# A change to a kernel

A Trainium2 kernel in raw Bass. Each change is traced through the code before it is run; then its result is given, and at the end why.

## The inputs

From the reference program:

~~~python
kernel_name = 'mk_gnn_preln_d4_gnn_r16_56ef97'
~~~

The reference program's inputs, by name, type and shape:

~~~text
x: float32 [3125, 128]
src: int32 [100000]
dst: int32 [100000]
edge_weight: float32 [100000]
L0_gnn_W_msg: float32 [2, 256, 256]
L0_gnn_b_msg: float32 [2, 256]
L0_gnn_W_ih: float32 [2, 384, 256]
L0_gnn_W_hh: float32 [2, 384, 128]
L0_gnn_b_ih: float32 [2, 384]
L0_gnn_b_hh: float32 [2, 384]
L1_gnn_W: float32 [128, 128]
L1_gnn_b: float32 [128]
L2_gnn_W_src: float32 [128, 128]
L2_gnn_b_src: float32 [128]
L2_gnn_W_dst: float32 [128, 128]
L2_gnn_b_dst: float32 [128]
L2_gnn_W_v: float32 [128, 128]
L2_gnn_b_v: float32 [128]
L3_gnn_W1: float32 [128, 128]
L3_gnn_b1: float32 [128]
L3_gnn_W_self: float32 [128, 128]
L3_gnn_W_neigh: float32 [128, 128]
L3_gnn_b_sage: float32 [128]
L3_gnn_W2: float32 [128, 128]
L3_gnn_b2: float32 [128]
~~~

## The kernel

This version passes the check below. Parts that the changes do not touch are left out, as marked.

~~~python
import concourse.bass as bass
from concourse import mybir
from contextlib import ExitStack
N = 3125
E = 100000
P = 128
F = 128
NBR = -(-N // P)
NB = 28
NG = NB // 4
TAIL = N - (NBR - 1) * P
TILE = 128
CT = 4
CE = CT * TILE
NC = 196
R = 4
IT = NC // R
EB = 7
TR = EB * P
FULL = E // TILE
REST = E - FULL * TILE
BIG = 1e30
EPS = 1e-5
NONE = 4096
WIN = 256
NT = -(-E // TILE)
NW = NT // 2
NCH = 7
CW = 512
MC = NCH * CW
X0 = N
PADC = MC - 1
ORDER = [6, 0, 1, 2, 3, 4, 5]
AEV = [2, 1, 3, 4, 5, 6, 7]
GRP = [(b, min(4, NBR - b)) for b in range(0, NBR, 4)]
NQ = NCH * len(GRP)
NTL = NCH * NBR
PAYR = 8
ADJ = NBR * P * MC
def build(nc, a, out):
    f32, bf16, i32 = mybir.dt.float32, mybir.dt.bfloat16, mybir.dt.int32
    ALU, ACT, AX = mybir.AluOpType, mybir.ActivationFunctionType, mybir.AxisListType
    ctx = ExitStack()
    with ctx:
        def sb(name, shape, dt=f32):
            return ctx.enter_context(nc.sbuf_tensor(name, shape, dt))
        def sem(name):
            return ctx.enter_context(nc.semaphore(name))
        def dram(name, shape, dt=f32):
            return nc.dram_tensor(name, shape, dt).ap()
# ... lines 51 to 56 left out
        tab_sv = dram("tab_sv", (NBR * P, 2 * F))
# ... lines 58 to 62 left out
        X = sb("X", [P, NBR, F])
        AH = sb("AH", [P, NBR, 2 * F])
        A = AH[:, :, 0:F]
        H = AH[:, :, F:2 * F]
        V = sb("V", [P, NB, F])
        HTx = sb("HTx", [P, NB * P + 1])
        HT = HTx[:, 0:NB * P]
        AT = V[:, :, :].rearrange("p b c -> p (b c)")
        VT = sb("VT", [P, NB * P])
        NWB = 29
        WT = sb("WT", [P, NWB, P])
        WD = sb("WD", [P, 5, P])
        brow = sb("brow", [1, 512])
        bmcol = sb("bmcol", [P, 2, 2])
        US = sb("US", [P, 2, 2, 3 * P])
# ... lines 78 to 80 left out
        ident = sb("ident", [P, P])
# ... lines 82 to 84 left out
        src_e = sb("src_e", [P, TR])
# ... lines 86 to 96 left out
        nident = sb("nident", [P, P])
# ... lines 98 to 124 left out
        hd = sb("hd", [P, 4])
        hdj = sb("hdj", [P, NCH, 4])
        pay = sb("pay", [P, PAYR, 2, 2])
        place = sb("place", [P, PAYR, 2], i32)
        dup = sb("dup", [P, 2, 2])
        tri = sb("tri", [P, P])
        stage = sb("stage", [P, R, CT], i32)
        G = sb("G", [P, R, CT, 2 * F])
        mring = sb("mring", [P, R, CE], bf16)
        ST = sb("ST", [P, 2, CE])
        OSF = sb("OSF", [P, 2, CT, 2 * F])
        OS = OSF[:, :, :, 0:F]
        RB = sb("RB", [P, 2, CE + 1])
        D01 = sb("D01", [P, 2, 2 * CE])
        GZ = VT[:, 0:R * CE].rearrange("p (s k f) -> p s k f", s=R, f=F)
        HM = VT[:, R * CE:(R + 2) * CE].rearrange("p (s e) -> p s e", s=2)
        DN = HT[:, 0:2 * CE].rearrange("p (s e) -> p s e", s=2)
        sring = HT[:, 2 * CE:4 * CE].bitcast(bf16).rearrange("p (s e) -> p s e", s=R)
        M2 = sb("M2", [P, 2, 2, 512])
        Ee, NV = M2[:, 0, :, :], M2[:, 1, :, :]
# ... lines 145 to 149 left out
        WN = big[:, 0:NWB * P].rearrange("p (b c) -> p b c", c=P)
        EV = big[:, 0:2 * 4 * 256].rearrange("p (s k c) -> p s k c", s=2, c=256)
        TF = M2[:, :, :, :].rearrange("p a b c -> p (a b c)")[:, 0:EB * F].rearrange("p (b f) -> p b f", f=F)
        P_t = V[:, 0:EB, :]
        lead = V[:, EB:2 * EB, :]
        fbc = V[:, 2 * EB:3 * EB, :]
        S_t = V[:, 3 * EB:4 * EB, :]
        rows_i = big[:, 0:NB * TILE].rearrange("p (j e) -> p j e", e=TILE).bitcast(i32)
        junk, head_t = (OSF[:, :, :, :].rearrange("p a b c -> p (a b c)")[:, k * TR:(k + 1) * TR].rearrange("p (b e) -> p b e", e=TILE) for k in range(2))
        src_f, first_t = (D01[:, :, :].rearrange("p a b -> p (a b)")[:, k * TR:(k + 1) * TR].rearrange("p (b e) -> p b e", e=TILE) for k in range(2))
        halves = AH[:, :, :].bitcast(bf16)
        split1, split2 = halves[:, :, 0:F], halves[:, :, F:2 * F]
        off_f = big[:, 0:NT]
        spare = big[:, 784:784 + NT]
        wsp = big[:, 1568:1568 + 2 * NT].bitcast(bf16).rearrange("p (t c) -> p t c", c=4)
        eqs = big[:, 3136:3136 + 512].bitcast(bf16).rearrange("p (s k e) -> p s k e", s=2, k=2)
        eqt = big[:, 3648:3648 + 256].bitcast(bf16).rearrange("p (s k e) -> p s k e", s=2, k=2)
        adj = big[:, 0:4 * 2 * CW].rearrange("p (s c u) -> p s c u", s=4, u=2)
        resid = big[:, 0:NBR * F].rearrange("p (b f) -> p b f", f=F)
        m2 = M2[:, :, :, :].rearrange("p a b c -> p (a b c)")
        dst_t, prev_t, sel = m2[:, 0:784], m2[:, 784:784 + 785], m2[:, 1600:1600 + P]
        onehot = m2[:, 0:4 * CW].rearrange("p (k c) -> p k c", c=CW)
        d01 = D01[:, :, :].rearrange("p a b -> p (a b)")
        col_t, tmp_t = d01[:, 0:784], d01[:, 784:1568]
        xcol_i = ST[:, :, :].rearrange("p a b -> p (a b)")[:, 0:784].bitcast(i32)
        rb = RB[:, :, :].rearrange("p a b -> p (a b)")
        xcols, xrows = rb[:, 0:CW], rb[:, CW:2 * CW].rearrange("p (k f) -> p k f", f=F)
        osf = OSF[:, :, :, :].rearrange("p a b c -> p (a b c)").bitcast(bf16)
        ring = [osf[:, 0:2048], osf[:, 2048:4096], ST[:, :, :].rearrange("p a b -> p (a b)").bitcast(bf16),
                mring[:, :, :].rearrange("p a b -> p (a b)")]
        PS = ctx.enter_context(nc.psum_tensor("PS", [P, 8, 512], f32))
        cleared = sem("cleared")
# ... lines 182 to 208 left out
        mev = sem("mev")
        gr = sem("gr")
        gact = sem("gact")
        gdve = sem("gdve")
        osem = sem("osem")
        zsem = sem("zsem")
        turn = sem("turn")
        staged = sem("staged")
        gath = [sem(f"gath{h}") for h in range(R)]
        scaled = sem("scaled")
        xt = sem("xt")
        scan = sem("scan")
        back = sem("back")
        ev = sem("ev")
        odma = [sem(f"odma{q}") for q in range(2)]
        mld = [sem(f"mld{h}") for h in range(R)]
        ga = sem("ga")
        gv = sem("gv")
        ge = sem("ge")
        gx = sem("gx")
        gfront = sem("gfront")
        gback = sem("gback")
        hm = sem("hm")
        dif = sem("dif")
# ... lines 233 to 239 left out
        gstaged = sem("gstaged")
        ggath = [sem(f"ggath{h}") for h in range(R)]
        zeroed = sem("zeroed")
# ... lines 243 to 269 left out
        SUM = [0, 1, 2, 4]
        BQ, B2 = 0, 384
        adj_v = adj_d[0:ADJ, :].rearrange("(r c) u -> r c u", c=MC)
        def KB(g):
            return min(4, NBR - 4 * g)
        def fori(eng, p, body):
            if p == 0:
                body(0, True)
                with eng.Fori(1, IT) as i:
                    body(i, False)
            else:
                with eng.Fori(0, IT) as i:
                    body(i, False)
        @block.sync
        def _(sp):
# ... lines 285 to 307 left out
            for tile, name in ((dst_i, "dst"), (src_i, "src"), (w_t, "edge_weight")):
                nfull = FULL // P
                sp.dma_start(tile[:, 0:nfull, :], a[name][0:nfull * P * TILE].rearrange("(b p e) -> p b e", p=P, e=TILE)).then_inc(ld, 16)
                sp.dma_start(tile[0:FULL - nfull * P, nfull, :], a[name][nfull * P * TILE:FULL * TILE].rearrange("(p e) -> p e", e=TILE)).then_inc(ld, 16)
                sp.dma_start(tile[FULL - nfull * P:FULL - nfull * P + 1, nfull, 0:REST], a[name][FULL * TILE:E].rearrange("(o e) -> o e", o=1)).then_inc(ld, 16)
# ... lines 313 to 326 left out
            def adj_load(d, n):
                j, b = ORDER[n // NBR], n % NBR
                sp.dma_start(adj[:, n % 4, :, :], adj_v[b * P:(b + 1) * P, j * CW:(j + 1) * CW, :]).then_inc(tld[n % 4], 16)
            def cnt_load(q):
                j, (b0, nb) = ORDER[q // len(GRP)], GRP[q % len(GRP)]
                sp.dma_start(ring[q % 4][:, 0:nb * CW].rearrange("p (b c) -> p b c", c=CW), cnt_d[j, :, b0:b0 + nb, :]).then_inc(cld[q % 4], 16)
            def cnt_store(q):
                j, (b0, nb) = ORDER[q // len(GRP)], GRP[q % len(GRP)]
                sp.wait_ge(cvt, (q // len(GRP)) * NBR + b0 + nb)
                sp.dma_start(cnt_d[j, :, b0:b0 + nb, :], ring[q % 4][:, 0:nb * CW].rearrange("p (b c) -> p b c", c=CW)).then_inc(cnst[q % 4], 16)
# ... lines 337 to 350 left out
            def weight_pass():
                for n in range(NTL):
                    if n >= 4:
                        sp.wait_ge(tdone, n - 3)
                    adj_load(2, n)
            def count_pass(k):
                for c in range(4):
                    sp.wait_ge(cnst[c], 16 * len(range(c, NQ, 4)))
                for q in range(NQ):
                    sp.wait_ge(gdone, (k + 1) * NQ + max(0, q - 3))
                    cnt_load(q)
            def att_pass():
                sp.wait_ge(segst, 16)
                def load(h, c):
                    at = bass.ds(c * CE, CE)
                    sp.dma_start(GZ[:, h, :, :], run_d[at, :].rearrange("(k e) f -> e k f", e=TILE)).then_inc(gld[h], 16)
                    sp.dma_start(mring[:, h, :], cut_d[at].partition_broadcast(P)).then_inc(gld[h], 16)
                    sp.dma_start(sring[:, h, :], seg_d[at].partition_broadcast(P)).then_inc(gld[h], 16)
                def store(q, c):
                    sp.wait_ge(ev, c + 1)
                    sp.dma_start(frac_d[bass.ds(c * CE, CE), :].rearrange("(k e) f -> e k f", e=TILE), OSF[:, q, :, :]).then_inc(odma[q], 16)
                for h in range(R):
                    load(h, h)
                def body(i, first, last):
                    for h in range(R):
                        c = i * R + h
                        if not last:
                            sp.wait_ge(dif, c + 1)
                            load(h, c + R)
                        if not (first and h < 2):
                            store(h % 2, c - 2)
                body(0, True, False)
                with sp.Fori(1, IT - 1) as i:
                    body(i, False, False)
                body(IT - 1, False, True)
                for c in (NC - 2, NC - 1):
                    store(c % 2, c)
# ... lines 388 to 390 left out
            for g in range(NG):
                sp.wait_ge(mev, MEV_L2 + g + 1)
                sp.dma_start(tab_sv[g * 512:g * 512 + KB(g) * P, :].rearrange("(k p) f -> p k f", p=P), EV[:, g % 2, 0:KB(g), :]).then_inc(attst[g % 2], 16)
            sp.dma_start(tab_d[0:NBR * P, :].rearrange("(j p) f -> p j f", p=P), V[:, 0:NBR, :]).then_inc(tabst, 16)
            sp.wait_ge(zsc, 16 * NBR)
# ... lines 396 to 398 left out
            for b in range(nf):
                sp.dma_start(at_tiles[b * P:(b + 1) * P, :], TF[:, b, :]).then_inc(zt, 16)
            sp.dma_start(at_tiles[nf * P:NC * CT, :], TF[0:NC * CT - nf * P, nf, :]).then_inc(zt, 16)
            sp.wait_ge(zt, 16 * (nf + 1))
            att_pass()
# ... lines 404 to 410 left out
        def _(pool):
            pool.memset(ident[:, :], 0.0).then_inc(cst, 1)
            pool.memset(ones[:, :], 1.0).then_inc(cst, 1)
            pool.memset(nident[:, :], 0.0).then_inc(cst2, 1)
            pool.wait_ge(cst2, 1)
            pool.affine_select(out=nident[:, :], in_=nident[:, :], compare_op=ALU.not_equal, fill=-1.0, base=0,
# ... lines 417 to 425 left out
            pool.affine_select(out=tri[:, :], in_=tri[:, :], compare_op=ALU.is_gt, fill=0.0, base=0,
                               pattern=[[1, P]], channel_multiplier=-1).then_inc(cst2, 1)
            pool.iota(iota_c[:, :].bitcast(i32), pattern=[[1, CW]], base=0, channel_multiplier=0).then_inc(cst2, 1)
            pool.wait_ge(cst, 1)
            pool.affine_select(out=ident[:, :], in_=ident[:, :], compare_op=ALU.not_equal, fill=1.0, base=0,
                               pattern=[[-1, P]], channel_multiplier=1).then_inc(cst, 1)
            def rows_of(dest, table, idx, done):
                pool.indirect_dma_start(dest, None, table, bass.IndirectOffsetOnAxis(ap=idx, axis=0)).then_inc(done, 16)
            pool.wait_ge(dpad, 32)
            pool.wait_ge(cg, 1)
# ... lines 436 to 438 left out
            pool.wait_ge(setup, 102)
            pool.iota(spare.bitcast(i32), pattern=[[TILE, NT]], base=ADJ, channel_multiplier=1).then_inc(spr, 1)
            pool.wait_ge(maskst, 48)
            for j in range(NB):
                rows_of(wlast[:, j:j + 1], wsum_d, last_i[:, j:j + 1], wg)
            def scatter():
                pool.wait_ge(filled, 16 * NBR)
                for w in range(NW):
                    s = w % PAYR
                    pool.wait_ge(payd, w + 1)
                    for k in range(2):
                        t = 2 * w + k
                        pool.indirect_dma_start(adj_d, bass.IndirectOffsetOnAxis(ap=place[:, s, k:k + 1], axis=0), pay[:, s, k, :], None).then_inc(sct[s], 16)
            def att_pass():
                pool.wait_ge(mev, MEV_L2 + NG)
                for j in range(NBR):
                    pool.indirect_dma_start(run_d, bass.IndirectOffsetOnAxis(ap=head_i[:, j:j + 1], axis=0), V[:, j, :], None).then_inc(zsc, 16)
                pool.wait_ge(tabst, 16)
                for b in range(EB):
                    rows_of(TF[:, b, :], tab_d, tfirst_i[:, b:b + 1], tfg)
                for q in range(2):
                    pool.wait_ge(attst[q], 16 * ((NG + 1 - q) // 2))
                def body(i, first):
                    for h in range(R):
                        pool.wait_ge(gstaged, i * R + h + 1)
                        pool.sem_inc(turn, 1)
                        for k in range(CT):
                            rows_of(G[:, h, k, :], tab_sv, stage[:, h, k:k + 1], ggath[h])
                fori(pool, 1, body)
            scatter()
            pool.wait_ge(runz, 64)
            att_pass()
            for q in range(2):
                pool.wait_ge(odma[q], 16 * (NC // 2))
            for j in range(NBR):
                rows_of(AH[:, j, :], frac_d, last_i[:, j:j + 1], agg[j // 4])
        @block.tensor
        def _(pe):
            def turn4(bank, blocks):
                for k, b in enumerate(blocks):
                    last = nc.tensor.transpose(PS[:, bank, k * P:(k + 1) * P], b, ident[:, :])
                return last
            state = {"tr": 0}
            def turn_nodes(src):
                for g in range(NG):
                    turn_group(src, g)
            def turn_group(src, g):
                n = state["tr"]
                if n >= 2:
                    pe.wait_ge(tre, n - 1)
                turn4(4 + n % 2, [src(4 * g + k) for k in range(KB(g))]).then_inc(tr, 1)
                state["tr"] += 1
# ... lines 491 to 551 left out
            def merge_pass():
                def keys(w):
                    if w >= 2:
                        pe.wait_ge(eqd, w - 1)
                    for k in range(2):
                        t = 2 * w + k
                        last = nc.tensor.matmul(PS[:, w % 2, k * P:(k + 1) * P], off_f[:, t:t + 1].to_broadcast([P, P]), ident[:, :], start=True, stop=True)
                    last.then_inc(keyed, 1)
                def sums(w):
                    s = w % 2
                    pe.wait_ge(eqd, w + 1)
                    if w >= 2:
                        pe.wait_ge(payd, w - 1)
                    for k in range(2):
                        for m in range(2):
                            nc.tensor.matmul(PS[:, 2 + s, k * 4:(k + 1) * 4], eqs[:, s, m, k * P:(k + 1) * P], wsp[:, 2 * w + m, :], start=m == 0, stop=m == 1)
                    nc.tensor.matmul(PS[:, 2 + s, 8:9], eqt[:, s, 0, :], wsp[:, 2 * w, 3:4], start=True, stop=True)
                    nc.tensor.matmul(PS[:, 2 + s, 9:10], eqs[:, s, 0, P:2 * P], wsp[:, 2 * w, 3:4], start=True, stop=False)
                    nc.tensor.matmul(PS[:, 2 + s, 9:10], eqt[:, s, 1, :], wsp[:, 2 * w, 3:4], start=False, stop=True).then_inc(ddm, 1)
                pe.wait_ge(prep2, 2)
                keys(0)
                for w in range(NW):
                    if w + 1 < NW:
                        keys(w + 1)
                    sums(w)
            def dense_pass(d, tile, after):
                f = {"n": 0}
                def fold(bank, w):
                    f["n"] += 1
                    pe.wait_ge(xrd, d + 1)
                    pe.wait_ge(ohd, NCH * d + f["n"])
                    for k in range(4):
                        last = nc.tensor.matmul(PS[:, bank, 0:w], xrows[:, k, :], onehot[:, k, 0:w], start=False, stop=k == 3, skip_group_check=True)
                    last.then_inc(acc, 1)
# ... lines 586 to 601 left out
            def counts(d, take):
                def tile(ci, b, o):
                    q = ci * len(GRP) + b // 4
                    if d == 0:
                        pe.wait_ge(cvt, ci * NBR + b + 1)
                    elif b % 4 == 0:
                        pe.wait_ge(cld[q % 4], 16 * (take * len(range(q % 4, NQ, 4)) + q // 4 + 1))
                    rhs = ring[q % 4][:, (b % 4) * CW:(b % 4 + 1) * CW]
                    for k, h in enumerate((split1, split2, split3)):
                        last = nc.tensor.matmul(o, h[:, b, :], rhs, start=b == 0 and k == 0, stop=b == NBR - 1 and k == 2, skip_group_check=True)
                    if b == sum(GRP[b // 4]) - 1:
                        last.then_inc(gdone, 1)
                return tile
            def weights(ci, b, o):
                n = ci * NBR + b
                pe.wait_ge(tld[n % 4], 16 * (len(range(n % 4, NTL, 4)) + n // 4 + 1))
                last = nc.tensor.matmul(o, V[:, b, :], adj[:, n % 4, :, 0], start=b == 0, stop=b == NBR - 1, skip_group_check=True)
                last.then_inc(tdone, 1)
            def att_pass():
                pe.wait_ge(cst2, 2)
                def front(i, h, c, young):
                    q = h % 2
                    pe.wait_ge(ggath[h], 64 * i + 64)
                    pe.wait_ge(hm, c + 1)
                    if not young:
                        pe.wait_ge(gfront, GF * (c - 2) + 1)
                    for k in range(CT):
                        o = PS[:, q, k * P:(k + 1) * P]
                        nc.tensor.matmul(o, G[:, h, k, 0:F], ident[:, :], is_transpose=True, start=True, stop=False)
                        last = nc.tensor.matmul(o, GZ[:, h, k, :], HM[:, q, k * P:(k + 1) * P], start=False, stop=True)
                    last.then_inc(ga, 1)
                def values(h, c, young):
                    q = h % 2
                    if not young:
                        pe.wait_ge(gback, GB * (c - 2) + 1)
                    turn4(6 + q, [G[:, h, k, F:2 * F] for k in range(CT)]).then_inc(gv, 1)
                def turn_back(q, c, young):
                    pe.wait_ge(gback, GB * c + GB)
                    if not (young and q == 0):
                        pe.wait_ge(ev, c)
                    turn4(2, [ST[:, q, k * P:(k + 1) * P] for k in range(CT)])
                    turn4(3, [DN[:, q, k * P:(k + 1) * P] for k in range(CT)]).then_inc(back, 1)
                def body(i, first, final):
                    for h in range(R):
                        c, q = i * R + h, h % 2
                        if not (final and h == R - 1):
                            front(i + (h + 1) // R, (h + 1) % R, c + 1, first and h < 1)
                        pe.wait_ge(gfront, GF * c + 3)
                        if not (first and h < 2):
                            pe.wait_ge(gx, c - 1)
                        nc.tensor.matmul(PS[:, 4 + q, :], ident[:, :], RB[:, q, 0:CE], start=True, stop=False)
                        nc.tensor.matmul(PS[:, 4 + q, :], nident[:, :], RB[:, q, 1:CE + 1], start=False, stop=False)
                        nc.tensor.matmul(PS[:, 4 + q, :], identb[:, :], mring[:, h, :], start=False, stop=True).then_inc(dif, 1)
                        if not (final and h == R - 1):
                            values((h + 1) % R, c + 1, first and h < 1)
                        if not (first and h < 2):
                            turn_back(q, c - 2, first)
                front(0, 0, 0, True)
                values(0, 0, True)
                body(0, True, False)
                with pe.Fori(1, IT - 1) as i:
                    body(i, False, False)
                body(IT - 1, False, True)
                for c in (NC - 2, NC - 1):
                    turn_back(c % 2, c, False)
# ... lines 667 to 695 left out
            def product(groups, alternate=True):
                for g in range(NG):
                    if g == 0 or not alternate:
                        if st["mm"]:
                            pe.wait_ge(mev, st["mm"])
                    elif g >= 2:
                        pe.wait_ge(mev, st["mm"] - 1)
                    groups(g).then_inc(mm, 1)
                    st["mm"] += 1
            def xw(g):
                for k in range(KB(g)):
                    last = nc.tensor.matmul(PS[:, 6 + g % 2, k * P:(k + 1) * P], HT[:, g * 512 + k * P:g * 512 + (k + 1) * P], WD[:, 0, :], start=True, stop=True)
                return last
# ... lines 709 to 716 left out
            def qkv(g):
                for k in range(KB(g)):
                    nc.tensor.matmul(PS[:, k, 0:384], HT[:, g * 512 + k * P:g * 512 + (k + 1) * P], WT[:, 26:29, :], start=True, stop=False)
                    last = nc.tensor.matmul(PS[:, k, 0:384], ones[0:1, :], brow[0:1, BQ:BQ + 384], start=False, stop=True)
                return last
# ... lines 722 to 732 left out
            def scale(g):
                n = st["inv"]
                if n >= 2:
                    pe.wait_ge(scl, n - 1)
                for k in range(KB(g)):
                    b = 4 * g + k
                    last = nc.tensor.matmul(PS[:, n % 2, k * P:(k + 1) * P], invdeg[:, b:b + 1].to_broadcast([P, P]), ident[:, :], start=True, stop=True)
                last.then_inc(inv, 1)
                st["inv"] += 1
            dense_pass(3, counts(3, 1), scale)
            pe.wait_ge(scl, NG)
            def hidden(g):
                n = slice(g * 512, g * 512 + KB(g) * P)
                nc.tensor.matmul(PS[:, 6 + g % 2, 0:KB(g) * P], WD[:, 2, :], VT[:, n], start=True, stop=False)
                return nc.tensor.matmul(PS[:, 6 + g % 2, 0:KB(g) * P], WD[:, 3, :], AT[:, n], start=False, stop=True)
            product(hidden)
            pe.wait_ge(mev, st["mm"])
            def last_product(g):
                for k in range(KB(g)):
                    nc.tensor.matmul(PS[:, 6 + g % 2, k * P:(k + 1) * P], HT[:, g * 512 + k * P:g * 512 + (k + 1) * P], WD[:, 4, :], start=True, stop=False)
                    last = nc.tensor.matmul(PS[:, 6 + g % 2, k * P:(k + 1) * P], ones[0:1, :], brow[0:1, B2:B2 + P], start=False, stop=True)
                return last
            product(last_product)
        @block.scalar
        def _(act):
            state = {"tr": 0, "mm": 0, "gr": 0}
            def take(dests):
                for d in dests:
                    n = state["tr"]
                    act.wait_ge(tr, n + 1)
                    nc.scalar.activation(d, PS[:, 4 + n % 2, 0:d.free_size()], ACT.Copy).then_inc(tre, 1)
                    state["tr"] += 1
            def groups(t):
                return [t[:, g * 512:g * 512 + KB(g) * P] for g in range(NG)]
# ... lines 767 to 775 left out
            def ln_sqrt(n):
                act.wait_ge(lnv, n)
                nc.scalar.activation(rstd[:, 0:NBR], tmpn[:, 0:NBR], ACT.Sqrt).then_inc(lns, 1)
            def take_agg(d, cols, raw, after):
                raw()
                nc.scalar.activation(xcols[:, 0:NW], PS[:, 6, X0 - 6 * CW:X0 - 6 * CW + NW], ACT.Copy).then_inc(xev, 1)
                for n, ci in enumerate([1, 0, 2, 3, 4, 5, 6]):
                    j, bank = ORDER[ci], 6 if ci == 0 else 4 + ci % 2
                    act.wait_ge(acc, NCH * d + n + 1)
                    nc.scalar.activation(cols[:, j * CW:j * CW + KB(j) * P], PS[:, bank, 0:KB(j) * P], ACT.Copy).then_inc(aev, 1)
                    if ci == 0:
                        after(ORDER[0])
                    elif ci >= 2:
                        after(ORDER[ci - 1])
                after(ORDER[-1])
            def att_pass():
                def fifth(q, c, young):
                    act.wait_ge(ga, c + 1)
                    if not young:
                        act.wait_ge(gfront, GF * (c - 2) + GF)
                    nc.scalar.activation(Ee[:, q, :], PS[:, q, :], ACT.Copy, scale=0.2).then_inc(ge, 1)
                def take_out(q, c, k):
                    act.wait_ge(back, c + 1)
                    if k is not None:
                        act.wait_ge(odma[q], 16 * k)
                    for b, o in ((2, 0), (3, F)):
                        last = nc.scalar.activation(OSF[:, q, :, o:o + F], PS[:, b, :].rearrange("p (k f) -> p k f", f=F), ACT.Copy)
                    last.then_inc(ev, 1)
                def body(i, first, final):
                    for h in range(R):
                        c, q = i * R + h, h % 2
                        if not (final and h == R - 1):
                            fifth(1 - q, c + 1, first and h < 1)
                        act.wait_ge(dif, c + 1)
                        if not (first and h < 2):
                            act.wait_ge(gback, GB * (c - 2) + GB)
                        nc.scalar.activation(D01[:, q, 0:CE], PS[:, 4 + q, :], ACT.Exp)
                        act.wait_ge(gfront, GF * c + GF)
                        nc.scalar.activation(D01[:, q, CE:2 * CE], D01[:, q, CE:2 * CE], ACT.Exp).then_inc(gx, 1)
                        if first and h >= 2:
                            take_out(q, c - 2, None)
                        elif not first:
                            take_out(q, c - 2, i * 2 + h // 2 - 1)
                fifth(0, 0, True)
                body(0, True, False)
                with act.Fori(1, IT - 1) as i:
                    body(i, False, False)
                body(IT - 1, False, True)
                for c in (NC - 2, NC - 1):
                    take_out(c % 2, c, NC // 2 - 1)
            ln_sqrt(1)
            act.wait_ge(zeroed, 1)
            for b in range(NBR):
                act.dma_start(adj_d[b * P * MC:(b + 1) * P * MC, :].rearrange("(p k c) u -> p k (c u)", p=P, c=CW),
                              rb[:, 0:2 * CW].unsqueeze(1).to_broadcast([P, NCH, 2 * CW])).then_inc(filled, 16)
            for k in range(4):
                act.dma_start(run_z[:, k * 29:(k + 1) * 29, :], rb[:, 0:896].unsqueeze(1).to_broadcast([P, 29, 896])).then_inc(runz, 16)
            for r in range(2):
                take(groups(HT))
# ... lines 835 to 838 left out
                def gates(g):
                    state["gr"] += 1
                    act.wait_ge(gr, state["gr"])
                    if state["gr"] > 1:
                        act.wait_ge(gdve, 2 * (state["gr"] - 1))
                    n = slice(0, KB(g))
                    nc.scalar.activation(rgate.rearrange("p (k c) -> p k c", c=P)[:, n, :], PS[:, n, 0:128], ACT.Sigmoid)
                    nc.scalar.activation(omz.rearrange("p (k c) -> p k c", c=P)[:, n, :], PS[:, n, 128:256], ACT.Sigmoid, scale=-1.0).then_inc(gact, 1)
                    act.wait_ge(gdve, 2 * state["gr"] - 1)
                    nc.scalar.activation(tnh[:, 0:KB(g) * P], cand[:, 0:KB(g) * P], ACT.Tanh).then_inc(gact, 1)
                def raw():
                    if r == 0:
                        act.wait_ge(filled, 16 * NBR)
                        act.wait_ge(runz, 64)
                    act.wait_ge(gdone, NQ * r + len(GRP))
# ... lines 854 to 862 left out
            assert state["mm"] == MEV_L1
            take_agg(2, VT, lambda: act.wait_ge(tdone, NBR), lambda g: None)
            take([A[:, 4 * g:4 * g + KB(g), :] for g in range(NG)])
            ln_sqrt(3)
# ... lines 867 to 882 left out
            take([V[:, 4 * g:4 * g + KB(g), :] for g in range(NG)])
            take_agg(3, AT, lambda: act.wait_ge(gdone, 2 * NQ + len(GRP)), lambda g: None)
            for g in range(NG):
                act.wait_ge(mm, state["mm"] + 1)
# ... lines 887 to 893 left out
        def _(dve):
            chain = {"n": 0}
            def step(ins):
                chain["n"] += 1
                ins.then_inc(nstep, 1)
                dve.wait_ge(nstep, chain["n"])
# ... lines 900 to 903 left out
            v.memset(w_t[:, :, :], 0.0).then_inc(cleared, 2)
            step(v.memset(onesb[:, :], 1.0))
            step(v.memset(bmul[:, :], 1.0))
            step(v.memset(bgate[:, :, :], 0.0))
            step(v.memset(hd_i[:, :], -1))
            v.memset(X[:, NBR - 1:NBR, :], 0.0).then_inc(cleared, 2)
            v.memset(RB[:, :, :], 0.0).then_inc(zeroed, 1)
            step(v.memset(carry[:, 0:1], 0.0))
            step(v.memset(zero[:, :], 0.0))
            dve.wait_ge(cleared, 4)
            dve.wait_ge(ld, 16 * 11)
            v.tensor_copy(src_f, src_i[:, :, :]).then_inc(setup, 1)
            step(v.tensor_copy(dst_f[:, :, :], dst_i[:, :, :]))
# ... lines 917 to 920 left out
            pv = PS[:, :, :].rearrange("p b c -> p (b c)")
            v.tensor_copy(src_e[:, :], pv[:, 0:TR]).then_inc(setup, 3)
            step(v.tensor_copy(identb[:, :], ident[:, :]))
            dve.wait_ge(prevld, 16)
# ... lines 925 to 929 left out
            def bc(t):
                return t[:, 0:NBR].unsqueeze(2).to_broadcast([P, NBR, F])
            def layernorm(n):
                x, c, h = X[:, 0:NBR, :], A[:, 0:NBR, :], H[:, 0:NBR, :]
                step(v.tensor_reduce(mean[:, 0:NBR], x, AX.X, ALU.add))
                step(v.tensor_scalar(mean[:, 0:NBR], mean[:, 0:NBR], 1.0 / F, None, ALU.mult))
                step(v.tensor_tensor(c, x, bc(mean), ALU.subtract))
                step(v.tensor_tensor(h, c, c, ALU.mult))
                step(v.tensor_reduce(tmpn[:, 0:NBR], h, AX.X, ALU.add))
                v.tensor_scalar(tmpn[:, 0:NBR], tmpn[:, 0:NBR], 1.0 / F, EPS, ALU.mult, ALU.add).then_inc(lnv, 1)
                dve.wait_ge(lns, n)
                step(v.reciprocal(rstd[:, 0:NBR], rstd[:, 0:NBR]))
                v.scalar_tensor_tensor(h, c, 0.0, bc(rstd), ALU.max, ALU.mult).then_inc(h_ready, 1)
            layernorm(1)
            step(v.tensor_copy(nval[:, :], nval_i[:, :]))
# ... lines 945 to 950 left out
            step(v.scalar_tensor_tensor(head_t, first_t, 1.0, src_f, ALU.add, ALU.mult))
            v.tensor_scalar(head_t, head_t, -1.0, None, ALU.add).then_inc(segm, 1)
            dve.wait_ge(pst, 2)
            step(v.tensor_copy(w_e[:, :], pv[:, 1024:1024 + TR]))
# ... lines 955 to 982 left out
            step(v.tensor_copy(row[:, 1:NB * P + 1], pv[0:1, 0:NB * P]))
            v.tensor_tensor(degrow[:, :], row[:, 1:NB * P + 1], row[:, 0:NB * P], ALU.subtract).then_inc(setup, 1)
            dve.wait_ge(pst, 7)
            v.tensor_copy(deg[:, :], PS[:, 7, 0:NB]).then_inc(setup, 1)
# ... lines 987 to 1024 left out
            dve.wait_ge(spr, 1)
            step(v.tensor_copy(spare, spare.bitcast(i32)))
            v.tensor_tensor(spare, spare, off_f, ALU.subtract).then_inc(prep2, 1)
            def gathered():
                for g in range(NG):
                    dve.wait_ge(agg[g], 16 * KB(g))
            def stage_ahead(h, tile, done):
                v.tensor_scalar(stage[:, h, :], src_e[:, bass.ds(tile, CT)], 0.0, None, ALU.add).then_inc(done, 1)
            def merge_pass():
                def equal(w):
                    s = w % 2
                    dve.wait_ge(keyed, w + 1)
                    if w >= 2:
                        dve.wait_ge(ddm, w - 1)
                    for m in range(2):
                        key = off_f[:, 2 * w + m:2 * w + m + 1]
                        v.scalar_tensor_tensor(eqt[:, s, m, :], PS[:, s, m * P:(m + 1) * P], key, tri[:, :], ALU.is_equal, ALU.mult)
                        last = v.tensor_scalar(eqs[:, s, m, :], PS[:, s, 0:WIN], key, None, ALU.is_equal)
                    last.then_inc(eqd, 1)
                def payload(w):
                    s = w % PAYR
                    dve.wait_ge(ddm, w + 1)
                    if w >= PAYR:
                        dve.wait_ge(sct[s], 32 * (w // PAYR))
                    sums = PS[:, 2 + w % 2, 0:8].rearrange("p (k c) -> p k c", c=4)
                    v.scalar_tensor_tensor(dup[:, w % 2, :], PS[:, 2 + w % 2, 8:10], 1.0, spare[:, 2 * w:2 * w + 2], ALU.min, ALU.mult).then_inc(dupd, 1)
                    v.tensor_reduce(pay[:, s, :, 0], sums[:, :, 0:3], AX.X, ALU.add)
                    v.tensor_copy(pay[:, s, :, 1], sums[:, :, 3])
                    dve.wait_ge(dupd, w + 1)
                    v.tensor_tensor(place[:, s, :], dup[:, w % 2, :], off_f[:, 2 * w:2 * w + 2], ALU.add).then_inc(payd, 1)
                dve.wait_ge(prep2, 2)
                equal(0)
                for w in range(NW):
                    if w + 1 < NW:
                        equal(w + 1)
                    payload(w)
            def split(h, scratch):
                step(v.tensor_copy(split1, h))
                step(v.tensor_tensor(scratch, h, split1, ALU.subtract))
                step(v.tensor_copy(split2, scratch))
                step(v.tensor_tensor(split3[:, :, :], scratch, split2, ALU.subtract))
                dve.sem_inc(hsr, 1)
            def dense_pass(d, chunk, after):
                def hot(n, j):
                    if d or n:
                        dve.wait_ge(acc, NCH * d + n)
                    for k in range(4):
                        last = v.tensor_scalar(onehot[:, k, :], iota_c[:, :], hdj[:, j, k:k + 1], None, ALU.is_equal)
                    last.then_inc(ohd, 1)
# ... lines 1074 to 1088 left out
            def unzip(ci):
                for b in range(NBR):
                    n, q = ci * NBR + b, ci * len(GRP) + b // 4
                    dve.wait_ge(tld[n % 4], 16 * (n // 4 + 1))
                    if b % 4 == 0 and q >= 4:
                        dve.wait_ge(gdone, q - 3)
                        dve.wait_ge(cnst[q % 4], 16 * (q // 4))
                    pairs = adj[:, n % 4, :, :].rearrange("p c u -> p (c u)").bitcast(bf16).rearrange("p (c u) -> p c u", u=4)
                    v.tensor_copy(ring[q % 4][:, (b % 4) * CW:(b % 4 + 1) * CW], pairs[:, :, 3]).then_inc(cvt, 1)
            def att_pass():
                step(v.memset(ST[:, :, :], 0.0))
                step(v.memset(RB[:, :, :], 0.0))
                dve.wait_ge(tre, TRE_L2)
                dve.wait_ge(mm, MEV_L2 + NG)
                for h in range(R):
                    stage_ahead(h, h * CT, gstaged)
                v.memset(DN, 0.0).then_inc(dn0, 1)
                dve.wait_ge(dn0, 1)
                def heads(i, h, c):
                    dve.wait_ge(gld[h], 48 * i + 48)
                    v.tensor_tensor(HM[:, h % 2, :].rearrange("p (k e) -> p k e", e=TILE),
                                    sring[:, h, :].rearrange("p (k e) -> p k e", e=TILE),
                                    head_e[:, bass.ds(c * CT, CT)].unsqueeze(2).to_broadcast([P, CT, TILE]),
                                    ALU.is_equal).then_inc(hm, 1)
                def weighted(h, c):
                    q = h % 2
                    dve.wait_ge(gx, c + 1)
                    dve.wait_ge(gv, c + 1)
                    v.tensor_tensor(NV[:, q, :], D01[:, q, CE:2 * CE], PS[:, 6 + q, :], ALU.mult).then_inc(gback, 1)
                def denominator(h, c, young, chunk0, final):
                    q = h % 2
                    if not young:
                        dve.wait_ge(back, c - 1)
                    if not chunk0:
                        dve.wait_ge(gback, GB * c)
                    v.tensor_tensor_scan(DN[:, q, :], D01[:, q, 0:CE], D01[:, q, CE:2 * CE], DN[:, 1 - q, CE - 1:CE], ALU.mult, ALU.add).then_inc(gback, 1)
                    if not final:
                        stage_ahead(h, (c + R) * CT, gstaged)
                def numerator(h, c):
                    q = h % 2
                    dve.wait_ge(gback, GB * c + 1)
                    v.tensor_tensor_scan(ST[:, q, :], D01[:, q, 0:CE], NV[:, q, :], ST[:, 1 - q, CE - 1:CE], ALU.mult, ALU.add).then_inc(gback, 1)
                def body(i, first, final):
                    for h in range(R):
                        c, q, hb = i * R + h, h % 2, (h - 1) % R
                        has_back = not (first and h < 1)
                        dve.wait_ge(ge, c + 1)
                        v.tensor_tensor(Ee[:, q, :], PS[:, q, :], Ee[:, q, :], ALU.max).then_inc(gfront, 1)
                        v.tensor_copy(RB[:, q, 0:1], RB[:, 1 - q, CE:CE + 1]).then_inc(gfront, 1)
                        dve.wait_ge(gfront, GF * c + 2)
                        v.tensor_tensor_scan(RB[:, q, 1:CE + 1], mring[:, h, :], Ee[:, q, :], RB[:, q, 0:1], ALU.add, ALU.max).then_inc(gfront, 1)
                        if has_back:
                            weighted(hb, c - 1)
                        dve.wait_ge(gfront, GF * c + 3)
                        v.tensor_tensor(D01[:, q, CE:2 * CE], Ee[:, q, :], RB[:, q, 1:CE + 1], ALU.subtract).then_inc(gfront, 1)
                        if has_back:
                            denominator(hb, c - 1, first and h < 3, first and h < 2, final and h > 0)
                        if not (final and h >= 2):
                            heads(i + (h + 2) // R, (h + 2) % R, c + 2)
                        if has_back:
                            numerator(hb, c - 1)
                heads(0, 0, 0)
                heads(0, 1, 1)
                body(0, True, False)
                with dve.Fori(1, IT - 1) as i:
                    body(i, False, False)
                body(IT - 1, False, True)
                weighted((NC - 1) % R, NC - 1)
                denominator((NC - 1) % R, NC - 1, False, False, True)
                numerator((NC - 1) % R, NC - 1)
            st = {"gr": 0, "inv": 0}
            for r in range(2):
                dve.wait_ge(h_ready, r + 1)
                if r == 0:
                    dve.wait_ge(maskst, 48)
# ... lines 1164 to 1216 left out
            def scale(g):
                n = st["inv"]
                dve.wait_ge(inv, n + 1)
                dve.wait_ge(aev, NCH * 3 + AEV[ORDER.index(g)])
                c = slice(g * 512, g * 512 + KB(g) * P)
                v.tensor_tensor(AT[:, c], AT[:, c], PS[:, n % 2, 0:KB(g) * P], ALU.mult).then_inc(scl, 1)
                st["inv"] += 1
            dense_pass(3, lambda ci: None, scale)
            dve.wait_ge(mev, MEV_L1 + 4 * NG)
            v.tensor_tensor(X[:, r_, :], X[:, r_, :], H[:, r_, :], ALU.add).then_inc(osem, 1)
MEV_L1 = NG
MEV_L2 = NG
TRE_L1 = 8 + 6 * NG
TRE_L2 = 8 + 7 * NG
TRE_H1N = 8 + 9 * NG
GF, GB = 4, 3
_INS = ["x", "src", "dst", "edge_weight", "L0_gnn_W_msg", "L0_gnn_b_msg", "L0_gnn_W_ih", "L0_gnn_W_hh",
        "L0_gnn_b_ih", "L0_gnn_b_hh", "L1_gnn_W", "L1_gnn_b", "L2_gnn_W_src", "L2_gnn_b_src", "L2_gnn_W_dst",
        "L2_gnn_b_dst", "L2_gnn_W_v", "L2_gnn_b_v", "L3_gnn_W1", "L3_gnn_b1", "L3_gnn_W_self",
        "L3_gnn_W_neigh", "L3_gnn_b_sage", "L3_gnn_W2", "L3_gnn_b2"]
def kernel(**inputs):
    import numpy as np
# ... lines 1239 to 1242 left out
    for name in _INS:
        arrays["in_" + name] = np.ascontiguousarray(inputs[name])
        aps[name] = nc.dram_tensor("in_" + name, arrays["in_" + name].shape,
                                   mybir.dt.from_np(arrays["in_" + name].dtype), kind="ExternalInput").ap()
    out = nc.dram_tensor("out", (N, F), mybir.dt.float32, kind="ExternalOutput").ap()
# ... lines 1248 to 1251 left out
~~~

## The check

Each version is built for the chip and then run in the instruction-level simulator with its race detector on. The run must end, and the outputs must be finite and agree with the reference within bounds. A version can fail by a data race, a semaphore race, a deadlock, NaN or inf, wrong values, a read of memory that it has not written, or a refusal by the build. The simulator fills memory that was never written with NaN and refuses most reads of bytes that still belong to an earlier tile.

## Change 1, to the kernel above

~~~diff
--- before.py
+++ after.py
@@ -128,13 +128,12 @@
         place = sb("place", [P, PAYR, 2], i32)
         dup = sb("dup", [P, 2, 2])
         tri = sb("tri", [P, P])
-        stage = sb("stage", [P, R, CT], i32)
         G = sb("G", [P, R, CT, 2 * F])
         mring = sb("mring", [P, R, CE], bf16)
         ST = sb("ST", [P, 2, CE])
         OSF = sb("OSF", [P, 2, CT, 2 * F])
         OS = OSF[:, :, :, 0:F]
-        RB = sb("RB", [P, 2, CE + 1])
+        RB = sb("RB", [P, 2 * CE + 1])
         D01 = sb("D01", [P, 2, 2 * CE])
         GZ = VT[:, 0:R * CE].rearrange("p (s k f) -> p s k f", s=R, f=F)
         HM = VT[:, R * CE:(R + 2) * CE].rearrange("p (s e) -> p s e", s=2)
@@ -157,6 +156,7 @@
         rows_i = big[:, 0:NB * TILE].rearrange("p (j e) -> p j e", e=TILE).bitcast(i32)
         junk, head_t = (OSF[:, :, :, :].rearrange("p a b c -> p (a b c)")[:, k * TR:(k + 1) * TR].rearrange("p (b e) -> p b e", e=TILE) for k in range(2))
         src_f, first_t = (D01[:, :, :].rearrange("p a b -> p (a b)")[:, k * TR:(k + 1) * TR].rearrange("p (b e) -> p b e", e=TILE) for k in range(2))
+        src_n = src_e[:, :].bitcast(i32)
         halves = AH[:, :, :].bitcast(bf16)
         split1, split2 = halves[:, :, 0:F], halves[:, :, F:2 * F]
         off_f = big[:, 0:NT]
@@ -172,7 +172,7 @@
         d01 = D01[:, :, :].rearrange("p a b -> p (a b)")
         col_t, tmp_t = d01[:, 0:784], d01[:, 784:1568]
         xcol_i = ST[:, :, :].rearrange("p a b -> p (a b)")[:, 0:784].bitcast(i32)
-        rb = RB[:, :, :].rearrange("p a b -> p (a b)")
+        rb = RB[:, :]
         xcols, xrows = rb[:, 0:CW], rb[:, CW:2 * CW].rearrange("p (k f) -> p k f", f=F)
         osf = OSF[:, :, :, :].rearrange("p a b c -> p (a b c)").bitcast(bf16)
         ring = [osf[:, 0:2048], osf[:, 2048:4096], ST[:, :, :].rearrange("p a b -> p (a b)").bitcast(bf16),
@@ -212,8 +212,7 @@
         gdve = sem("gdve")
         osem = sem("osem")
         zsem = sem("zsem")
-        turn = sem("turn")
-        staged = sem("staged")
+        carried = sem("carried")
         gath = [sem(f"gath{h}") for h in range(R)]
         scaled = sem("scaled")
         xt = sem("xt")
@@ -458,13 +457,15 @@
                     rows_of(TF[:, b, :], tab_d, tfirst_i[:, b:b + 1], tfg)
                 for q in range(2):
                     pool.wait_ge(attst[q], 16 * ((NG + 1 - q) // 2))
-                def body(i, first):
-                    for h in range(R):
-                        pool.wait_ge(gstaged, i * R + h + 1)
-                        pool.sem_inc(turn, 1)
-                        for k in range(CT):
-                            rows_of(G[:, h, k, :], tab_sv, stage[:, h, k:k + 1], ggath[h])
-                fori(pool, 1, body)
+                pool.wait_ge(gstaged, 1)
+                for c in range(NC):
+                    h = c % R
+                    if c >= R:
+                        pool.wait_ge(ga, c - R + 1)
+                        pool.wait_ge(gv, c - R + 1)
+                    for k in range(CT):
+                        t = c * CT + k
+                        rows_of(G[:, h, k, :], tab_sv, src_n[:, t:t + 1], ggath[h])
             scatter()
             pool.wait_ge(runz, 64)
             att_pass()
@@ -624,7 +625,7 @@
                     pe.wait_ge(ggath[h], 64 * i + 64)
                     pe.wait_ge(hm, c + 1)
                     if not young:
-                        pe.wait_ge(gfront, GF * (c - 2) + 1)
+                        pe.wait_ge(gfront, GF * (c - 2) + 3)
                     for k in range(CT):
                         o = PS[:, q, k * P:(k + 1) * P]
                         nc.tensor.matmul(o, G[:, h, k, 0:F], ident[:, :], is_transpose=True, start=True, stop=False)
@@ -646,11 +647,13 @@
                         c, q = i * R + h, h % 2
                         if not (final and h == R - 1):
                             front(i + (h + 1) // R, (h + 1) % R, c + 1, first and h < 1)
-                        pe.wait_ge(gfront, GF * c + 3)
+                        pe.wait_ge(gfront, GF * c + 2)
+                        if q == 0:
+                            pe.wait_ge(carried, i * (R // 2) + h // 2 + 1)
                         if not (first and h < 2):
-                            pe.wait_ge(gx, c - 1)
-                        nc.tensor.matmul(PS[:, 4 + q, :], ident[:, :], RB[:, q, 0:CE], start=True, stop=False)
-                        nc.tensor.matmul(PS[:, 4 + q, :], nident[:, :], RB[:, q, 1:CE + 1], start=False, stop=False)
+                            pe.wait_ge(gback, GB * (c - 2) + GB)
+                        nc.tensor.matmul(PS[:, 4 + q, :], ident[:, :], RB[:, q * CE:(q + 1) * CE], start=True, stop=False)
+                        nc.tensor.matmul(PS[:, 4 + q, :], nident[:, :], RB[:, q * CE + 1:(q + 1) * CE + 1], start=False, stop=False)
                         nc.tensor.matmul(PS[:, 4 + q, :], identb[:, :], mring[:, h, :], start=False, stop=True).then_inc(dif, 1)
                         if not (final and h == R - 1):
                             values((h + 1) % R, c + 1, first and h < 1)
@@ -792,7 +795,7 @@
                 def fifth(q, c, young):
                     act.wait_ge(ga, c + 1)
                     if not young:
-                        act.wait_ge(gfront, GF * (c - 2) + GF)
+                        act.wait_ge(gfront, GF * (c - 2) + 1)
                     nc.scalar.activation(Ee[:, q, :], PS[:, q, :], ACT.Copy, scale=0.2).then_inc(ge, 1)
                 def take_out(q, c, k):
                     act.wait_ge(back, c + 1)
@@ -807,9 +810,7 @@
                         if not (final and h == R - 1):
                             fifth(1 - q, c + 1, first and h < 1)
                         act.wait_ge(dif, c + 1)
-                        if not (first and h < 2):
-                            act.wait_ge(gback, GB * (c - 2) + GB)
-                        nc.scalar.activation(D01[:, q, 0:CE], PS[:, 4 + q, :], ACT.Exp)
+                        nc.scalar.activation(PS[:, 4 + q, :], PS[:, 4 + q, :], ACT.Exp)
                         act.wait_ge(gfront, GF * c + GF)
                         nc.scalar.activation(D01[:, q, CE:2 * CE], D01[:, q, CE:2 * CE], ACT.Exp).then_inc(gx, 1)
                         if first and h >= 2:
@@ -907,7 +908,7 @@
             step(v.memset(bgate[:, :, :], 0.0))
             step(v.memset(hd_i[:, :], -1))
             v.memset(X[:, NBR - 1:NBR, :], 0.0).then_inc(cleared, 2)
-            v.memset(RB[:, :, :], 0.0).then_inc(zeroed, 1)
+            v.memset(RB[:, :], 0.0).then_inc(zeroed, 1)
             step(v.memset(carry[:, 0:1], 0.0))
             step(v.memset(zero[:, :], 0.0))
             dve.wait_ge(cleared, 4)
@@ -1028,8 +1029,6 @@
             def gathered():
                 for g in range(NG):
                     dve.wait_ge(agg[g], 16 * KB(g))
-            def stage_ahead(h, tile, done):
-                v.tensor_scalar(stage[:, h, :], src_e[:, bass.ds(tile, CT)], 0.0, None, ALU.add).then_inc(done, 1)
             def merge_pass():
                 def equal(w):
                     s = w % 2
@@ -1097,11 +1096,11 @@
                     v.tensor_copy(ring[q % 4][:, (b % 4) * CW:(b % 4 + 1) * CW], pairs[:, :, 3]).then_inc(cvt, 1)
             def att_pass():
                 step(v.memset(ST[:, :, :], 0.0))
-                step(v.memset(RB[:, :, :], 0.0))
+                step(v.memset(RB[:, :], 0.0))
+                step(v.tensor_copy(src_n, src_e[:, :]))
+                dve.sem_inc(gstaged, 1)
                 dve.wait_ge(tre, TRE_L2)
                 dve.wait_ge(mm, MEV_L2 + NG)
-                for h in range(R):
-                    stage_ahead(h, h * CT, gstaged)
                 v.memset(DN, 0.0).then_inc(dn0, 1)
                 dve.wait_ge(dn0, 1)
                 def heads(i, h, c):
@@ -1115,34 +1114,35 @@
                     dve.wait_ge(gx, c + 1)
                     dve.wait_ge(gv, c + 1)
                     v.tensor_tensor(NV[:, q, :], D01[:, q, CE:2 * CE], PS[:, 6 + q, :], ALU.mult).then_inc(gback, 1)
-                def denominator(h, c, young, chunk0, final):
+                def denominator(h, c, young, chunk0):
                     q = h % 2
                     if not young:
                         dve.wait_ge(back, c - 1)
                     if not chunk0:
                         dve.wait_ge(gback, GB * c)
-                    v.tensor_tensor_scan(DN[:, q, :], D01[:, q, 0:CE], D01[:, q, CE:2 * CE], DN[:, 1 - q, CE - 1:CE], ALU.mult, ALU.add).then_inc(gback, 1)
-                    if not final:
-                        stage_ahead(h, (c + R) * CT, gstaged)
+                    v.tensor_tensor_scan(DN[:, q, :], PS[:, 4 + q, :], D01[:, q, CE:2 * CE], DN[:, 1 - q, CE - 1:CE], ALU.mult, ALU.add).then_inc(gback, 1)
                 def numerator(h, c):
                     q = h % 2
                     dve.wait_ge(gback, GB * c + 1)
-                    v.tensor_tensor_scan(ST[:, q, :], D01[:, q, 0:CE], NV[:, q, :], ST[:, 1 - q, CE - 1:CE], ALU.mult, ALU.add).then_inc(gback, 1)
+                    v.tensor_tensor_scan(ST[:, q, :], PS[:, 4 + q, :], NV[:, q, :], ST[:, 1 - q, CE - 1:CE], ALU.mult, ALU.add).then_inc(gback, 1)
                 def body(i, first, final):
                     for h in range(R):
                         c, q, hb = i * R + h, h % 2, (h - 1) % R
                         has_back = not (first and h < 1)
                         dve.wait_ge(ge, c + 1)
-                        v.tensor_tensor(Ee[:, q, :], PS[:, q, :], Ee[:, q, :], ALU.max).then_inc(gfront, 1)
-                        v.tensor_copy(RB[:, q, 0:1], RB[:, 1 - q, CE:CE + 1]).then_inc(gfront, 1)
-                        dve.wait_ge(gfront, GF * c + 2)
-                        v.tensor_tensor_scan(RB[:, q, 1:CE + 1], mring[:, h, :], Ee[:, q, :], RB[:, q, 0:1], ALU.add, ALU.max).then_inc(gfront, 1)
+                        e0 = q * CE
+                        v.tensor_tensor(PS[:, q, :], PS[:, q, :], Ee[:, q, :], ALU.max).then_inc(gfront, 1)
+                        if q == 0:
+                            v.tensor_copy(RB[:, 0:1], RB[:, 2 * CE:2 * CE + 1]).then_inc(carried, 1)
+                            dve.wait_ge(carried, i * (R // 2) + h // 2 + 1)
+                        dve.wait_ge(gfront, GF * c + 1)
+                        v.tensor_tensor_scan(RB[:, e0 + 1:e0 + CE + 1], mring[:, h, :], PS[:, q, :], RB[:, e0:e0 + 1], ALU.add, ALU.max).then_inc(gfront, 1)
                         if has_back:
                             weighted(hb, c - 1)
-                        dve.wait_ge(gfront, GF * c + 3)
-                        v.tensor_tensor(D01[:, q, CE:2 * CE], Ee[:, q, :], RB[:, q, 1:CE + 1], ALU.subtract).then_inc(gfront, 1)
+                        dve.wait_ge(gfront, GF * c + 2)
+                        v.tensor_tensor(D01[:, q, CE:2 * CE], PS[:, q, :], RB[:, e0 + 1:e0 + CE + 1], ALU.subtract).then_inc(gfront, 1)
                         if has_back:
-                            denominator(hb, c - 1, first and h < 3, first and h < 2, final and h > 0)
+                            denominator(hb, c - 1, first and h < 3, first and h < 2)
                         if not (final and h >= 2):
                             heads(i + (h + 2) // R, (h + 2) % R, c + 2)
                         if has_back:
@@ -1154,7 +1154,7 @@
                     body(i, False, False)
                 body(IT - 1, False, True)
                 weighted((NC - 1) % R, NC - 1)
-                denominator((NC - 1) % R, NC - 1, False, False, True)
+                denominator((NC - 1) % R, NC - 1, False, False)
                 numerator((NC - 1) % R, NC - 1)
             st = {"gr": 0, "inv": 0}
             for r in range(2):
@@ -1229,7 +1229,7 @@
 TRE_L1 = 8 + 6 * NG
 TRE_L2 = 8 + 7 * NG
 TRE_H1N = 8 + 9 * NG
-GF, GB = 4, 3
+GF, GB = 3, 3
 _INS = ["x", "src", "dst", "edge_weight", "L0_gnn_W_msg", "L0_gnn_b_msg", "L0_gnn_W_ih", "L0_gnn_W_hh",
         "L0_gnn_b_ih", "L0_gnn_b_hh", "L1_gnn_W", "L1_gnn_b", "L2_gnn_W_src", "L2_gnn_b_src", "L2_gnn_W_dst",
         "L2_gnn_b_dst", "L2_gnn_W_v", "L2_gnn_b_v", "L3_gnn_W1", "L3_gnn_b1", "L3_gnn_W_self",
~~~

### Trace

1. Diff in order.
   - `stage` tile dropped. `RB` goes from `[P, 2, CE + 1]` (two separate 513-column halves) to `[P, 2 * CE + 1]` (1025 columns). `src_n` is an i32 view of `src_e`. `rb` is now `RB[:, :]`.
   - Semaphores `turn` and `staged` dropped, `carried` added.
   - Pool: the Fori is replaced by 196 unrolled chunks gathering into `G[:, h]` by `src_n`, gated by `ga` and `gv`.
   - PE: `front` waits `gfront` GF*(c-2)+3. The dif matmuls wait scan, `carried` (even chunks) and `gback`, and read flat RB slices.
   - ACT: `fifth` waits GF*(c-2)+1. The first Exp is in place in PSUM bank 4+q, and its `gback` wait is gone.
   - DVE: in-place index conversion, one `gstaged` increment, no `stage_ahead`. The max goes in place to bank q, the carry copy is for q==0 only, and the scans read bank 4+q. GF is 3.

2. Index conversion. `step(v.tensor_copy(src_n, src_e[:, :]))` writes each 4-byte word over its own source and waits for completion, then `dve.sem_inc(gstaged, 1)`. Pool waits `gstaged` 1, so every index column t up to 783 is written before the first gather. TR is 896, so t is in bounds. Other users of `src_e` lie partly in left-out lines. No printed line reads it as f32 later.

3. Does the earlier `gstaged` let a gather hit G while other data sits there? The definition of `big` is left out, and its views reach 4096 columns, the size of G, so an alias is plausible. Pool first waits `mev` MEV_L2+NG and both full `attst` counts (16*4 each), so all EV groups are written and stored before a gather. That closes the visible case.

4. G ring reuse. Chunk 4 (h=0) waits `ga` 1 and `gv` 1. `ga` follows the F-half transposes and `gv` follows the value transposes of chunk 0, which are all of G's readers. Chunk 195 waits 192 on each. `ggath[h]` gains 64 per trip. PE consumed the earlier 64 before `ga` could rise, so increments from two trips cannot mix.

5. Banks 0/1. Per chunk, `gfront` now gets max, scan and subtract: three, equal to GF. PE overwrites bank q for chunk c after GF*(c-2)+3, the subtract of c-2, which is the last reader. ACT overwrites Ee after GF*(c-2)+1, the max, now Ee's only reader. The DVE max waits `ge`, after ACT's read of the bank. No two engines meet in a bank here.

6. Operands. Each DVE instruction has at most one PSUM tensor input: PS with Ee, mring with PS, PS with RB, PS with D01, PS with NV. The Trainium skill's PSUM page limits VectorE to one PSUM tensor input and requires 4-byte writes. All these PSUM tiles are fp32, and ACT's in-place Exp writes fp32. Legal.

7. Banks 4/5. PE's dif for c waits `gback` 3*(c-2)+3, the numerator of c-2, bank 4+q's last reader. ACT waits `dif`. DVE reads the bank after `weighted` has waited `gx` c+1, whose increment sits on the second Exp behind the first in ACT's FIFO. For h<2 in the first trip no earlier chunk has used the bank. D01's first half is no longer used in this pass, so the wait dropped from ACT has nothing left to guard.

8. Deadlock? At body c PE needs subtract(c-1) for front(c+1). DVE reaches that after `gx` of c-2, from dif(c-2), issued two bodies before. dif(c) needs scan(c), which needs `ge` of c from front(c), issued in PE body c-1. It also needs numerator(c-2), at the end of DVE body c-1. All are produced earlier, so there is no cycle. At the tail, c=195 has no front, and turn_back for 194 and 195 waits on gback counts that are reached.

9. `carried`. Chunks 0, 2, 4 count to 1, 2, 3, and i*2 + h//2 + 1 gives the same numbers; at i=48, h=2 it is 98. The copy for chunk c overwrites RB[0], last read on PE by dif(c-2). DVE body c-1 ran `weighted` of c-2, which waited `gx` of c-2, hence its dif. RB[0] is safe.

10. Flat RB boundary. Even chunks scan into columns 1..512, odd chunks into 513..1024. PE for an odd chunk reads `RB[:, q * CE:(q + 1) * CE]` = columns 512..1023, so column 512 is shared: it is the last output of the even scan and the first operand of the odd dif. Is the next even scan ordered after that PE read?

11. Take chunks 1 and 2. dif(1) reads column 512 on PE. Scan(2) on DVE writes columns 1..512. The DVE waits before scan(2) in body h=2 are `ge` 3, `carried` 2 and `gfront` 7.
    - `ge` 3 comes from ACT's `fifth` for chunk 2, which stands before `act.wait_ge(dif, 2)` in ACT body 1 and waits only `ga` 3 and gfront 1.
    - `ga` 3 comes from front(2), which PE issues before dif(1).
    - `carried` 2 and `gfront` 7 are DVE's own.

12. Earlier DVE waits. Body 1 ran `weighted` of chunk 0 (`gx` 1, so dif(0) only), denominator(0), heads(3) and numerator(0). heads(3) waits a load that at the start was unconditional; in a steady trip the load of c+1 follows dif(c-3). `weighted` of chunk 1, the first DVE line that implies dif(1), comes after scan(2).

13. So nothing orders PE's read of RB[512] in dif(1) against DVE's write of it in scan(2). A middle trip is alike: for even c=100, scan(100) is gated by ge of 100 and gx of 98, while dif(99) may still be pending. PE order puts dif(99) after front(100), but `ga` signals front alone. The old halves did not share this column: scan(c) overwrote only what dif(c-2) read. Odd scans write 513..1024 while dif of the even chunk reads 0..512, so only even scans conflict, 97 times.

14. Ranking. The unordered write/read pair at RB column 512 exists on every schedule and is first met at chunk 2. If the write landed early, values would also be off, but the detector should report the race first. The other new accesses close through the waits traced in steps 2 to 9, `gback`, `gx` and `gfront` among them. The forecast is a data race on RB between PE and DVE.

Verdict before the run: it fails with a data race (chance of passing: 6 in 100).

### Result

The version failed with a data race.

~~~text
RaceCondition: Single-core race (core 0)
WRITE(RB) without proper synchronization with prior op READ(RB) which is PE instruction #5531, but this WRITE is only synchronized with PE instructions through #5530.
Prior Instruction I-14441 :  PE Matmult wait:S[gfront]>=5 out=[dt.float32@PS_set+2560:[[4096, 128], [1, 512]]] in=[dt.float32@RB_set+512:[[1025, 128], [1, 512]], dt.float32@ident_set:[[128, 128], [1, 128]]] start_tensor_calc=True stop_tensor_calc=False tile_size=(128, 128) tile_position=(0, 0) 
Current Instruction I-22520 : DVE TensorScalarPtr wait:S[gfront]>=7 out=[dt.float32@RB_set+1:[[1025, 128], [1, 512]]] in=[dt.bfloat16@mring_set+1024:[[2048, 128], [1, 512]], dt.float32@RB_set:[[1025, 128], [1, 1]], dt.float32@PS_set:[[4096, 128], [1, 512]]] op0=AluOpType.add reverse0=False op1=AluOpType.max reverse1=False apply_transpose=False is_tensor_scalar_addr=False is_scalar_tensor_tensor=True is_tensor_tensor_scan=True negate_second_output=False  update:S[gfront]++1
~~~

## Trying a fix

Steps 10 to 13 found this fault. PE #5531, with `S[gfront]>=5`, is the `ident` matmul of dif(1), reading from RB_set+512. The DVE write with `S[gfront]>=7` is scan(2), on columns 1 to 512. Every even scan after the first needs dif(c-1).

~~~diff
--- before.py
+++ after.py
@@ -1136,4 +1136,6 @@
                             v.tensor_copy(RB[:, 0:1], RB[:, 2 * CE:2 * CE + 1]).then_inc(carried, 1)
                             dve.wait_ge(carried, i * (R // 2) + h // 2 + 1)
+                            if has_back:
+                                dve.wait_ge(dif, c)
                         dve.wait_ge(gfront, GF * c + 1)
                         v.tensor_tensor_scan(RB[:, e0 + 1:e0 + CE + 1], mring[:, h, :], PS[:, q, :], RB[:, e0:e0 + 1], ALU.add, ALU.max).then_inc(gfront, 1)
~~~

`dif` at c means dif(c-1) has read column 512 before the even scan rewrites it; chunk 0 has no earlier reader. The risk is a deadlock, but dif(c-1) needs only scan(c-1), the numerator of c-3 and what front(c) takes from DVE bodies up to c-2, all before this wait. Odd scans stay covered by `gx`. What remains is a second fault hidden by the first, such as the in-place `src_e` conversion against left-out lines. Chance of passing: 85 in 100.

The patched version passed the check.

The run confirms that waiting for `dif` at c orders the even scan behind dif(c-1), without deadlock; the patched version was not run on a chip. It cures the fault and gives up the overlap of that scan with dif(c-1). Of the matmuls of dif(c-1), only the `ident` one reads column 512, so an increment of its own there would be enough to order the scan. The forecast's "needs only" is too narrow: PE order also brings in `ggath` and `ev` waits, none of which needs DVE body c.

## Why change 1 failed

The deciding rule, from the Trainium skill's overview, is that engines run independently and unsynchronized access to the same memory is a real hazard. A run on a chip can therefore give wrong values; how often the write would win is not run.

Before the change, separate 513-column halves and the carry copy between them protected these lines: a scan overwrote only what dif(c-2) had read, and `weighted(hb, c - 1)` in the DVE body before had already waited for that through `gx`.

The trace in hindsight. The forecast before the first run was right, by the right cause; steps 10 to 13 decided it. The count of 97 even scans (chunks 2 to 194) holds.

Step 3 is false in "full `attst` counts (16*4 each)": `16 * ((NG + 1 - q) // 2)` gives 64 for q=0 and 48 for q=1; both are still the full counts. Step 1's "the scans read bank 4+q" holds for the denominator and numerator scans; the scan into `RB` reads bank q. Step 3 also rested on the left-out definition of `big`, and step 2 partly on left-out users of `src_e`. The patched version, with one added wait, shows no fault the check can see in the remaining changes.

To carry over. When two alternating buffers are merged so that one half's last column becomes the other's first, recheck every reader of that shared column against the next writer. A wait that covered reads two chunks back does not cover the read one chunk back.
